# A change to a kernel

A Trainium2 kernel in raw Bass. Each change is traced through the code before it is run; then its result is given, and at the end why.

## The inputs

From the reference program:

~~~python
kernel_name = 'mk_decoder_postln_d2_seqx_r8_98fb0b'
~~~

The reference program's inputs, by name, type and shape:

~~~text
x: float32 [8, 128, 512]
ctx_4096: float32 [8, 128, 512]
mask_1x1xSxS2_ff0: float32 [1, 1, 128, 128]
L0_attn_w_down: float32 [128, 512]
L0_attn_b_down: float32 [128]
L0_attn_w_up: float32 [512, 128]
L0_attn_b_up: float32 [512]
L0_attn_gate1: float32 []
L0_attn_hy_in_w: float32 [552, 128]
L0_attn_hy_conv_w: float32 [288, 1, 7]
L0_attn_hy_conv_b: float32 [288]
L0_attn_hy_dt_bias: float32 [4]
L0_attn_hy_A_log: float32 [4]
L0_attn_hy_D: float32 [4]
L0_attn_hy_fcD_w: float32 [4, 256]
L0_attn_hy_norm_w: float32 [256]
L0_attn_hy_out_w: float32 [128, 256]
L0_xattn_Wq: float32 [1536, 512]
L0_xattn_Wk: float32 [384, 512]
L0_xattn_Wv: float32 [384, 512]
L0_xattn_Wo: float32 [512, 1536]
L0_ffn_gate_w: int32 [512, 1792]
L0_ffn_gate_z: int32 [4, 1792]
L0_ffn_gate_s: float32 [4, 1792]
L0_ffn_up_w: int32 [512, 1792]
L0_ffn_up_z: int32 [4, 1792]
L0_ffn_up_s: float32 [4, 1792]
L0_ffn_down_w: int32 [1792, 512]
L0_ffn_down_z: int32 [14, 512]
L0_ffn_down_s: float32 [14, 512]
L1_attn_w_qkv: float32 [1536, 512]
L1_attn_b_qkv: float32 [1536]
L1_attn_w_out: float32 [512, 512]
L1_attn_b_out: float32 [512]
L1_xattn_Wq: float32 [4096, 512]
L1_xattn_Wk: float32 [1024, 512]
L1_xattn_Wv: float32 [1024, 512]
L1_xattn_Wo: float32 [512, 4096]
L1_xattn_q_norm_w: float32 [128]
L1_xattn_k_norm_w: float32 [128]
L1_ffn_W: float32 [512, 512]
L1_ffn_b: float32 [512]
L1_ffn_A: float32 [8, 16, 512]
L1_ffn_B: float32 [8, 512, 16]
L1_ffn_router_W: float32 [8, 512]
L1_ffn_router_b: float32 [8]
~~~

## The kernel

This version passes the check below. Parts that the changes do not touch are left out, as marked.

~~~python
import itertools
import math
from contextlib import ExitStack
import numpy as np
import concourse.bass as bass
from concourse import mybir
from concourse.alu_op_type import AluOpType as ALU
FP32 = mybir.dt.float32
F32R = mybir.dt.float32r
INT32 = mybir.dt.int32
ACT = mybir.ActivationFunctionType
AX = mybir.AxisListType.X
P = 128
B, S, D = 8, 128, 512
KC = D // P
TOK = B * S
HALF = 512
# ... lines 18 to 22 left out
class Memory:
    def __init__(self, sb):
# ... lines 25 to 29 left out
        self.ident, self.ones = sb("ident", [P, P]), sb("ones", [P, P])
        self.minus_half = sb("minus_half", [P, 32])
        self.stats, self.meanvar = sb("stats", [P, B, 6]), sb("meanvar", [P, B, 2])
        self.var, self.rstd = sb("var", [P, B]), sb("rstd", [P, B])
        self.norm_bank = None
class Late:
    def __init__(self, sb):
        self.q_hi, self.q_lo = (sb("late_" + n, [P, 2, KC, D], F32R) for n in ("q_hi", "q_lo"))
        self.kv_hi, self.kv_lo = (sb("late_" + n, [P, 2, KC, 2 * P], F32R) for n in ("kv_hi", "kv_lo"))
        self.o_hi, self.o_lo = (sb("late_" + n, [P, 2, KC, D], F32R) for n in ("o_hi", "o_lo"))
        self.r_w, self.r_b = sb("late_r_w", [P, KC, B]), sb("late_r_b", [B, B])
        self.raw_o = sb("late_raw_o", [P, KC, D])
        self.bias = self.raw_o[:, 1, :]
class Chain:
    def __init__(self, eng, sem, per=0, turn=0):
        self.eng, self.sem, self.base, self.n, self.per = eng, sem, turn * per, 0, per
    def step(self, ins):
        self.n += 1
        ins.then_inc(self.sem, 1)
        self.eng.wait_ge(self.sem, self.base + self.n)
    def end(self):
        assert self.n == self.per, (self.n, self.per)
def first_q(m):
# ... lines 53 to 58 stand in the diff
    return pe.matmul(out, a_hi, b_lo, start=False, stop=last)
def norm_sems(sem, tag):
    return {n: sem(f"{tag}_{n}") for n in (
            "stats", "aggr", "var", "rstd", "x", "turned", "hi", "lo")}
def norm_vector(dve, m, s, transposed=True):
    for b in range(B):
        dve.bn_stats(m.stats[:, b, :], m.xtok[:, b, :]).then_inc(s["stats"], 1)
    dve.wait_ge(s["stats"], B)
    for b in range(B):
        dve.bn_aggr(m.meanvar[:, b, :], m.stats[:, b, :]).then_inc(s["aggr"], 1)
    dve.wait_ge(s["aggr"], B)
    dve.tensor_scalar(m.var[:, :], m.meanvar[:, :, 1], LN_EPS, None, ALU.add).then_inc(s["var"], 1)
    dve.wait_ge(s["rstd"], 1)
    for b in range(B + 2):
        if b < B:
            dve.tensor_scalar(m.xtok[:, b, :], m.xtok[:, b, :], m.meanvar[:, b, 0:1], m.rstd[:, b:b + 1],
                              ALU.subtract, ALU.mult).then_inc(s["x"], 1)
        if transposed and b >= 2:
            t = b - 2
# ... lines 78 to 83 left out
def norm_tensor(pe, m, s):
    for b in range(B):
# ... lines 86 to 88 left out
        for c in range(KC):
            last = pe.transpose(m.norm_bank[b % 2][:, c * P:(c + 1) * P], m.xtok[:, b, c * P:(c + 1) * P], m.ident[:, :])
# ... lines 91 to 99 left out
L = B
# ... lines 101 to 104 left out
def hydra_stage(nc, m, io, sem):
    with ExitStack() as ctx:
# ... lines 107 to 153 left out
        bank = [pb(f"bank{i}") for i in range(6)]
        skip_bank = pb("skip_bank", L * NH)
        ld = {n: sem("hy_ld_" + n) for n in ("x0", "x1", "gelu", "in", "conv", "small", "up", "ctx", "kv")}
        s = {n: sem("hy_" + n) for n in (
            "ident", "consts", "mid", "mid_act", "wconv", "w_out", "alpha", "alpha_exp", "a_exp", "na", "z_mm",
# ... lines 159 to 163 left out
        with nc.Block() as block:
            @block.sync
            def _(sp_):
# ... lines 167 to 186 left out
            def _(pool):
# ... lines 188 to 200 left out
                pool.memset(m.ident[:, :], 0.0).then_inc(s["ident"], 1)
                pool.wait_ge(s["ident"], 1)
                pool.affine_select(out=m.ident[:, :], in_=m.ident[:, :], compare_op=ALU.not_equal, fill=1.0, base=0,
                                   pattern=[[-1, P]], channel_multiplier=1).then_inc(s["ident"], 1)
# ... lines 205 to 216 left out
            def _(pe):
                def z_and_dt(i, t):
# ... lines 219 to 225 left out
                    pe.matmul(bank[t % 2][:, 0:ZDT], u[:, token(t)], w_zdt[:, :], start=True, stop=True).then_inc(s["z_mm"], 1)
                def conv(i, t):
# ... lines 228 to 231 left out
                    for k in range(first, TAPS):
                        last = pe.matmul(bank[2 + t % 4][:, 0:CONV], u[:, token(t - (TAPS - 1) + k)], w_conv[:, k, :],
                                         start=k == first, stop=k == TAPS - 1)
                    last.then_inc(s["c_mm"], 1)
                def turn_xs(i, t):
# ... lines 237 to 241 left out
                    for c in range(2):
                        last = pe.transpose(bank[t % 2][:, c * P:(c + 1) * P], xbc[:, t, c * P:(c + 1) * P], m.ident[:, :])
# ... lines 244 to 249 left out
                def mixed_sum(i, t):
# ... lines 251 to 254 left out
                    for src in SUMMED:
                        last = pe.matmul(bank[2 + t % 2][:, 0:DIN], m.ident[:, :], prod[n % PRODS][:, src, :], start=src == 0, stop=src == L - 1)
                    last.then_inc(s["y_mm"], 1)
                def turn_y(i, t):
# ... lines 259 to 262 left out
                    for c in range(2):
                        last = pe.transpose(bank[4 + t % 2][:, c * P:(c + 1) * P], yz[:, t % GATED, c * P:(c + 1) * P], m.ident[:, :])
                    last.then_inc(s["y_tr"], 1)
                def project_out(i, t):
                    n = L * i + t
                    pe.wait_ge(s["y_T"], n + 1)
                    if t >= 2:
                        pe.wait_ge(s["u"], n - 1)
                    for c in range(2):
                        last = pe.matmul(bank[t % 2][:, 0:DM], yT[:, t % 2, c, :], w_out[:, c, :], start=c == 0, stop=c == 1)
                    last.then_inc(s["o_mm"], 1)
                def turn_u(i, t):
                    n = L * i + t
                    pe.wait_ge(s["o_out"], n + 1)
                    pe.transpose(bank[t % 2][:, DM:2 * DM], u_tok[:, t % 2, :], m.ident[:, :]).then_inc(s["u_tr"], 1)
                pe.wait_ge(ld["gelu"], 32)
                for h in range(2):
                    pe.wait_ge(ld[f"x{h}"], 16)
                    for c in range(KC):
                        last = pe.matmul(bank[2 + h][:, :], w_down[:, c, :], xT0[:, c, h * HALF:(h + 1) * HALF],
                                         start=c == 0, stop=c == KC - 1)
# ... lines 284 to 289 stand in the diff
                    if i == 0:
                        pe.wait_ge(s["wconv"], 1)
                        pe.wait_ge(s["w_out"], 2)
                    for t in range(L):
                        conv(i, t)
                        if t >= 3:
                            turn_xs(i, t - 3)
                        if t >= 5:
                            skip(i, t - 5)
                    for t in range(L - 3, L):
# ... lines 300 to 310 stand in the diff
                            turn_u(i, t - 4)
                pe.wait_ge(ld["up"], 48)
                for b in range(B):
                    pe.wait_ge(s["mixed"], b // 4 + 1)
                    if b >= 2:
                        pe.wait_ge(s["resid"], b - 1)
                    pe.matmul(bank[2 + b % 2][:, :], hm[:, token(b)], w_up[:, :], start=True, stop=True).then_inc(s["up_mm"], 1)
            @block.scalar
            def _(act):
                def silu_xbc(i, t):
                    act.wait_ge(s["c_out"], L * i + t + 1)
                    act.activation(xbc[:, t, :], xbc[:, t, :], ACT.Silu).then_inc(s["xbc"], 1)
                def out_xsT(i, t):
                    act.wait_ge(s["xs_tr"], L * i + t + 1)
                    act.activation(xsT[:, :, token(t)], bank[t % 2][:, 0:DIN].rearrange("p (c n) -> p c n", c=2), ACT.Copy).then_inc(s["xs_T"], 1)
                def square(i, t):
                    n = L * i + t
                    act.wait_ge(s["yz"], n + 1)
                    if n:
                        act.wait_ge(s["ssq"], n)
                    act.activation(junk[:, :], yz[:, t % GATED, :], ACT.Square, accum_out=ssq[:, t:t + 1]).then_inc(s["ssq"], 1)
                def out_yT(i, t):
# ... lines 333 to 335 left out
                    act.activation(yT[:, t % 2, :, :], bank[4 + t % 2][:, 0:DIN].rearrange("p (c n) -> p c n", c=2), ACT.Copy).then_inc(s["y_T"], 1)
                def out_rows(i, t):
# ... lines 338 to 342 left out
                    act.activation(u_tok[:, t % 2, :], bank[t % 2][:, 0:DM], ACT.Copy, scale=rms[:, t:t + 1]).then_inc(s["o_out"], 1)
                def out_uT(i, t):
                    act.wait_ge(s["u_tr"], L * i + t + 1)
                    act.activation(uT[:, token(t)], bank[t % 2][:, DM:2 * DM], ACT.Copy).then_inc(s["u"], 1)
                for h in range(2):
                    act.wait_ge(s["mid"], h + 1)
                    act.activation(x_mid[:, h * HALF:(h + 1) * HALF], bank[2 + h][:, :], ACT.Gelu, bias=b_down[:, :]).then_inc(s["mid_act"], 1)
# ... lines 350 to 353 left out
                for i in range(LAYERS):
                    for t in range(L):
                        act.wait_ge(s["z_mm"], L * i + t + 1)
                        act.activation(z_act[:, t, :], bank[t % 2][:, 0:DIN], ACT.Silu)
                        act.activation(dt_raw[:, t, :, :].rearrange("p a h -> p (a h)"), bank[t % 2][:, DIN:ZDT], ACT.Copy).then_inc(s["z_out"], 1)
# ... lines 359 to 381 left out
            def _(dve):
                ch = Chain(dve, s["chain"])
                v, e, z, z2, q = sp[2], sp[1], sp[3], sp[4], sp[5]
                def conv_bias(i, t):
                    dve.wait_ge(s["c_mm"], L * i + t + 1)
                    dve.tensor_tensor(xbc[:, t, :], bank[2 + t % 4][:, 0:CONV], conv_b[:, :], ALU.add).then_inc(s["c_out"], 1)
# ... lines 388 to 453 left out
                def gated(i, t):
# ... lines 455 to 459 left out
                    dve.tensor_tensor(yz[:, t % GATED, :], bank[2 + t % 2][:, 0:DIN], z_act[:, t, :], ALU.mult).then_inc(s["yz"], 1)
# ... lines 461 to 512 left out
                for b in range(B):
                    dve.wait_ge(s["up_mm"], b + 1)
                    dve.tensor_tensor(m.xtok[:, b, :], m.xtok[:, b, :], bank[2 + b % 2][:, :], ALU.add).then_inc(s["resid"], 1)
def cross0_stage(nc, m, io, sem):
    G, HD, Q = 4, 96, 4
    ROW, BLOCKS = 32, 3
    FEATS = G * HD
    KEYS = 2 * P
    UNITS = Q * B
# ... lines 522 to 524 left out
    STEPS = UNITS + 4
    with ExitStack() as ctx:
# ... lines 527 to 539 left out
        kT = sb("kT", [P, BLOCKS, B, KEYS])
        v = sb("v", [P, B, 2, FEATS])
        qT = sb("qT", [P, 2, BLOCKS, 2 * P])
        prob = sb("prob", [P, 3, Q, KEYS])
        prT = sb("prT", [P, 2 * Q, P])
        peak, total, inv = (sb(n, [P, 3, Q]) for n in ("peak", "total", "inv"))
        score = pb("score", 4 * HALF)
        score4 = score[:, :].rearrange("p (r n) -> p r n", r=4)
        turn = pb("turn", 2 * HALF)
        pv, rows = pb("pv"), pb("rows")
        m.norm_bank = [pv, rows]
        s = {n: sem("xa0_" + n) for n in (
            "k_hi", "k_lo", "v_hi", "v_lo", "ld_q", "ld_o", "ld_next", "hi", "split_q", "split_o", "pre_mm", "pre_ev", "q_mm", "q",
            "score", "peak", "exp", "inv", "norm", "turn", "prT", "pv", "out_hi", "out_lo", "rows", "add")}
# ... lines 554 to 568 left out
        with nc.Block() as block_:
            @block_.sync
            def _(sp):
# ... lines 572 to 592 left out
            def _(pool):
# ... lines 594 to 623 left out
                for t in range(STEPS):
# ... lines 625 to 627 left out
                    if t < UNITS:
                        pool.wait_ge(s["inv"], t + 1)
                        pool.tensor_tensor(prob[:, t % 3, :, :], prob[:, t % 3, :, :], bc(inv[:, t % 3, :], 2, [P, Q, KEYS]),
# ... lines 631 to 638 left out
            def _(pe):
# ... lines 640 to 649 left out
                def queries(f, out):
                    p = f // 2
                    i, cols = p // 4, slice(p % 4 * 2 * P, (p % 4 + 1) * 2 * P)
                    if f % (2 * 4) == 0:
                        pe.wait_ge(s["split_q"], PIECES_Q * (i + 1))
                    hi, lo = wq(i)
                    for n, j in enumerate(wide_blocks(f)):
                        for c in range(KC):
                            last = three(pe, out[:, n * 2 * P:(n + 1) * 2 * P], block(hi, c, j), block(lo, c, j),
                                         m.xT_hi[:, c, cols], m.xT_lo[:, c, cols], c == 0, c == KC - 1)
                    return last.then_inc(s["q_mm"], 1)
                def turn_first(b):
                    pe.wait_ge(n0["x"], b + 1)
                    if b >= 2:
                        pe.wait_ge(n0["lo"], b - 1)
                    for c in range(KC):
                        last = pe.transpose(m.norm_bank[b % 2][:, c * P:(c + 1) * P], m.xtok[:, b, c * P:(c + 1) * P], m.ident[:, :])
                    last.then_inc(n0["turned"], 1)
                def item(n):
# ... lines 669 to 674 stand in the diff
                    if b >= B - 2:
                        turn_first(b - (B - 2))
                pe.wait_ge(s["k_lo"], KC)
                for n in range(2 * BLOCKS):
                    keys(item(B + n), m.cT_hi, m.cT_lo, n // 2, n % 2).then_inc(s["pre_mm"], 1)
                    turn_first(2 + n)
                for b in range(B):
                    pe.wait_ge(n0["lo"], b + 1)
                    values_of(item(CTX_ITEMS + b)[:, 0:FEATS], m.xT_hi, m.xT_lo, b).then_inc(s["pre_mm"], 1)
                for n in range(2 * BLOCKS):
                    keys(item(CTX_ITEMS + B + n), m.xT_hi, m.xT_lo, n // 2, n % 2).then_inc(s["pre_mm"], 1)
                for f in range(3):
                    queries(f, item(2 * CTX_ITEMS + f))
                def scores(u):
                    i, b = u // B, u % B
                    p = u // 2
                    if u == 0:
                        pe.wait_ge(s["pre_ev"], 2 * CTX_ITEMS)
                    pe.wait_ge(s["q"], 2 * p + 2 if u >= 2 else 3)
                    if u:
                        pe.wait_ge(s["exp"], u)
                    for j in range(BLOCKS):
                        for r in range(G):
                            part = slice(r * ROW, (r + 1) * ROW)
                            last = pe.matmul(score4[:, r, 0:KEYS], qT[part, p % 2, j, (u % 2) * P:(u % 2 + 1) * P], kT[part, j, b, :],
                                             start=j == 0, stop=j == BLOCKS - 1)
                    last.then_inc(s["score"], 1)
                def turned(u):
                    pe.wait_ge(s["norm"], u + 1)
                    if u:
                        pe.wait_ge(s["prT"], u)
                    for r in range(G):
                        for k in range(2):
                            n = 2 * r + k
                            last = pe.transpose(turn[:, n * P:(n + 1) * P], prob[:, u % 3, r, k * P:(k + 1) * P], m.ident[:, :])
                    last.then_inc(s["turn"], 1)
                def values(u):
                    b = u % B
                    pe.wait_ge(s["prT"], u + 1)
# ... lines 714 to 717 left out
                    for j in range(BLOCKS):
                        for k in range(2):
                            for r in range(G):
                                f = r * HD + j * ROW
                                last = pe.matmul(pv[r * ROW:(r + 1) * ROW, j * P:(j + 1) * P], v[:, b, k, f:f + ROW], prT[:, 2 * r + k, :],
                                                 start=k == 0, stop=k == 1)
                    last.then_inc(s["pv"], 1)
                def out_rows(u):
                    i = u // B
                    pe.wait_ge(s["out_lo"], u + 1)
                    pe.wait_ge(s["q"], min(u + 6, FILLS))
                    if u % B == 0:
                        pe.wait_ge(s["split_o"], PIECES_O * (i + 1))
                    if u:
                        pe.wait_ge(s["add"], u)
                    hi, lo = wo(i)
                    for j in range(BLOCKS):
                        cols = slice(j * P, (j + 1) * P)
                        last = three(pe, rows[:, :], out_hi[:, u % 2, cols], out_lo[:, u % 2, cols], hi[:, j, :], lo[:, j, :],
                                     j == 0, j == BLOCKS - 1)
                    last.then_inc(s["rows"], 1)
                def turn_batch(b):
                    u = UNITS - B + b
# ... lines 741 to 750 stand in the diff
                    if 0 <= t - 3 < UNITS:
                        out_rows(t - 3)
                    if 0 <= t - 2 < UNITS:
                        values(t - 2)
                    if t + 3 < FILLS:
                        if t >= 3:
                            pe.wait_ge(s["add"], t - 2)
                        elif t:
                            pe.wait_ge(s["q"], t + 3)
                        else:
                            pe.wait_ge(n0["lo"], B)
                        queries(t + 3, rows[:, :])
            @block_.scalar
            def _(act):
                def evac(n):
                    if n < 2 * CTX_ITEMS:
                        act.wait_ge(s["pre_mm"], n + 1)
                    else:
                        act.wait_ge(s["q_mm"], n - 2 * CTX_ITEMS + 1)
                    return score4[:, n % 4, :]
# ... lines 771 to 800 left out
                for t in range(STEPS):
                    u = t - 2
                    if 0 <= u < UNITS:
                        act.wait_ge(s["turn"], u + 1)
                        if u:
                            act.wait_ge(s["pv"], u)
                        act.activation(prT[:, :, :].rearrange("p h n -> p (h n)"), turn[:, :], ACT.Copy).then_inc(s["prT"], 1)
                    u = t - 4
                    if UNITS - B <= u < UNITS:
                        batch_high(act, m, n1, u % B, pv[:, :])
                    if t < UNITS:
                        act.wait_ge(s["peak"], t + 1)
                        if t >= 3:
                            act.wait_ge(s["turn"], t - 2)
                        for r in range(G):
                            last = act.activation(prob[:, t % 3, r, :], score4[:, r, 0:KEYS], ACT.Exp, bias=peak[:, t % 3, r:r + 1],
                                                  accum_out=total[:, t % 3, r:r + 1])
                        last.then_inc(s["exp"], 1)
                    u = t - 2
                    if 0 <= u < UNITS:
                        act.wait_ge(s["pv"], u + 1)
                        if u >= 2:
                            act.wait_ge(s["rows"], u - 1)
                        act.activation(out_hi[:, u % 2, :], pv[:, 0:BLOCKS * P], ACT.Copy).then_inc(s["out_hi"], 1)
# ... lines 825 to 829 left out
            def _(dve):
# ... lines 831 to 837 left out
                for t in range(STEPS):
                    if t < UNITS:
                        dve.wait_ge(s["score"], t + 1)
                        if t >= 3:
                            dve.wait_ge(s["exp"], t - 2)
                        dve.tensor_reduce(peak[:, t % 3, :], score4[:, :, 0:KEYS], AX, ALU.max, negate=True).then_inc(s["peak"], 1)
                    u = t - 4
                    if UNITS - B <= u < UNITS:
                        batch_low(dve, m, n1, u % B, pv[:, :])
# ... lines 847 to 856 left out
                    if t < UNITS:
                        dve.wait_ge(s["exp"], t + 1)
# ... lines 859 to 862 left out
                    if 0 <= u < UNITS:
# ... lines 864 to 866 left out
                        dve.tensor_tensor(out_lo[:, u % 2, :], pv[:, 0:BLOCKS * P], raw(out_hi[:, u % 2, :]), ALU.subtract).then_inc(s["out_lo"], 1)
# ... lines 868 to 870 left out
def cross1_stage(nc, m, io, sem):
    G, HD, Q = 8, 128, 4
    UNITS = G * B
    QW, KW = Q * HD, 2 * HD
    PIECES_Q, PIECES_KV, PIECES_O = 4, 2, 4
    STEPS = UNITS + 4
    with ExitStack() as ctx:
# ... lines 878 to 893 left out
        qp, kvp, qt, kt, score, turn, mixed, rows = (pb(n) for n in ("qp", "kvp", "qt", "kt", "score", "turn", "mixed", "rows"))
        s = {n: sem("xa1_" + n) for n in (
            "ld_q", "ld_kv", "ld_o", "ld_c", "kv0_hi", "q0_hi", "kv0_lo", "q0_lo", "hi", "split_q", "split_kv", "split_o",
            "nw", "kv_mm", "q_mm", "ksq", "v", "v_lo", "sq", "ssq", "ms", "rs", "qn", "kn", "qk_turn", "kT", "qT", "score", "masked",
            "peak", "exp", "inv", "norm", "turn", "prT", "pr_lo", "pv", "out_hi", "out_lo", "rows", "add")}
        n4 = norm_sems(sem, "n4")
        with nc.Block() as block:
            @block.sync
            def _(sp):
# ... lines 903 to 936 left out
            def _(pool):
# ... lines 938 to 968 left out
                for t in range(STEPS):
# ... lines 970 to 992 left out
            def _(pe):
# ... lines 994 to 1007 left out
                def project_q(u):
# ... lines 1009 to 1014 left out
                    for c in range(KC):
                        if u == 0 and c % 2 == 0:
                            pe.wait_ge(s["q0_lo"], c // 2 + 1)
                        last = three(pe, qp[:, :], m.xT_hi[:, c, cols], m.xT_lo[:, c, cols],
                                     q_hi[:, g % 2, c, :], q_lo[:, g % 2, c, :], c == 0, c == KC - 1)
                    last.then_inc(s["q_mm"], 1)
                def turn_qk(u):
# ... lines 1022 to 1027 left out
                    pe.transpose(kt[:, 0:P], kn[:, :], m.ident[:, :])
                    for h in range(Q):
                        last = pe.transpose(qt[:, h * P:(h + 1) * P], qn[:, h, :], m.ident[:, :])
# ... lines 1031 to 1038 left out
                def turned(u):
# ... lines 1040 to 1042 left out
                    for h in range(Q):
                        last = pe.transpose(turn[:, h * P:(h + 1) * P], prob[:, u % 2, h, :], m.ident[:, :])
                    last.then_inc(s["turn"], 1)
                def values(u):
# ... lines 1047 to 1049 left out
                        pe.wait_ge(s["out_lo"], u)
                    three(pe, mixed[:, :], v_hi[:, u % 3, :], v_lo[:, u % 3, :], pr_hi[:, :, :].rearrange("p h n -> p (h n)"),
                          pr_lo[:, :, :].rearrange("p h n -> p (h n)"), True, True).then_inc(s["pv"], 1)
                def out_rows(u):
                    g = u // B
                    pe.wait_ge(s["out_lo"], u + 1)
                    if u % B == 0:
                        pe.wait_ge(s["split_o"], PIECES_O * (g + 1))
                    if u:
                        pe.wait_ge(s["add"], u)
                    for h in range(Q):
                        last = three(pe, rows[:, :], out_hi[:, u % 2, h, :], out_lo[:, u % 2, h, :],
                                     o_hi[:, g % 2, h, :], o_lo[:, g % 2, h, :], h == 0, h == Q - 1)
                    last.then_inc(s["rows"], 1)
                def turn_batch(u):
                    if u < UNITS - B:
                        return
                    if u == UNITS - B:
                        pe.wait_ge(s["kT"], u + 4)
                    else:
# ... lines 1070 to 1077 stand in the diff
                    if t >= 1:
                        scores(t - 1)
                    if t >= 2:
                        values(t - 2)
                    if t >= 4:
# ... lines 1083 to 1100 stand in the diff
                act.activation(kv_hi[:, 0, :, :], raw_kv[:, :, :], ACT.Copy).then_inc(s["kv0_hi"], 1)
                for i in range(2):
                    act.activation(q_hi[:, 0, 2 * i:2 * i + 2, :], raw_q[:, 2 * i:2 * i + 2, :], ACT.Copy).then_inc(s["q0_hi"], 1)
                act.wait_ge(s["nw"], 1)
                for t in range(STEPS):
                    u = t - 1
                    if 0 <= u < UNITS:
                        act.wait_ge(s["qk_turn"], u + 1)
                        if u:
                            act.wait_ge(s["score"], u)
                        act.activation(kT[:, :], kt[:, 0:P], ACT.Copy, scale=nw2[:, :]).then_inc(s["kT"], 1)
                        act.activation(qT[:, :, :].rearrange("p h n -> p (h n)"), qt[:, :], ACT.Copy).then_inc(s["qT"], 1)
                    if t < UNITS:
                        act.wait_ge(s["kv_mm"], t + 1)
                        if t:
                            act.wait_ge(s["ksq"], t)
                            act.wait_ge(s["ms"], t)
                        act.activation(kn[:, :], kvp[:, 0:HD], ACT.Square, accum_out=ssq[:, Q:Q + 1]).then_inc(s["ksq"], 1)
                        if t >= 3:
                            act.wait_ge(s["pv"], t - 2)
                        act.activation(v_hi[:, t % 3, :], kvp[:, HD:KW], ACT.Copy).then_inc(s["v"], 1)
                    u = t - 2
                    if 0 <= u < UNITS:
                        act.wait_ge(s["turn"], u + 1)
                        if u:
                            act.wait_ge(s["pv"], u)
                        act.activation(pr_hi[:, :, :].rearrange("p h n -> p (h n)"), turn[:, :], ACT.Copy).then_inc(s["prT"], 1)
                    if t < UNITS:
# ... lines 1129 to 1131 left out
                        act.activation(qn[:, :, :].rearrange("p h n -> p (h n)"), qp[:, :], ACT.Square).then_inc(s["sq"], 1)
# ... lines 1133 to 1136 left out
                    if 0 <= u < UNITS:
                        act.wait_ge(s["pv"], u + 1)
# ... lines 1139 to 1142 left out
                    if 0 <= u < UNITS:
# ... lines 1144 to 1147 left out
                        last.then_inc(s["exp"], 1)
            @block.vector
            def _(dve):
# ... lines 1151 to 1158 left out
                for t in range(STEPS):
                    u = t - 2
                    if 0 <= u < UNITS:
                        dve.wait_ge(s["exp"], u + 1)
# ... lines 1163 to 1176 left out
                    if t < UNITS:
                        dve.wait_ge(s["v"], t + 1)
                        if t >= 3:
                            dve.wait_ge(s["pv"], t - 2)
                        dve.tensor_tensor(v_lo[:, t % 3, :], kvp[:, HD:KW], raw(v_hi[:, t % 3, :]), ALU.subtract).then_inc(s["v_lo"], 1)
                    u = t - 2
                    if 0 <= u < UNITS:
                        dve.wait_ge(s["prT"], u + 1)
                        if u:
                            dve.wait_ge(s["pv"], u)
                        dve.tensor_tensor(pr_lo[:, :, :].rearrange("p h n -> p (h n)"), turn[:, :],
# ... lines 1188 to 1199 left out
                    if 0 <= u < UNITS:
                        dve.wait_ge(s["score"], u + 1)
                        if u >= 2:
                            dve.wait_ge(s["turn"], u - 1)
# ... lines 1204 to 1206 left out
                        if u >= 2:
                            dve.wait_ge(s["exp"], u - 1)
# ... lines 1209 to 1212 left out
                    if t < UNITS:
# ... lines 1214 to 1217 left out
                        dve.tensor_tensor(qn[:, :, :], qp[:, :].rearrange("p (h n) -> p h n", h=Q), bc(rs[:, 0:Q], 2, [P, Q, HD]),
# ... lines 1219 to 1244 left out
def ffn0_stage(nc, m, io, sem):
    UNITS = len(TABLE)
    RING = 6
# ... lines 1248 to 1251 left out
    with ExitStack() as ctx:
# ... lines 1253 to 1266 left out
        ring = [pb(f"ring{i}") for i in range(RING)]
        rows = [pb(f"rows{i}") for i in range(2)]
        s = {n: sem("ff_" + n) for n in (
            "ld_even", "ld_odd", "ld_dn", "ld_next", "w_first", "w", "sT_mm", "sT", "grp", "ca", "cd", "sum", "silu", "h", "h_hi", "h_lo",
# ... lines 1271 to 1280 left out
        def by_act(q):
            return 3 * (q // 8) + q % 8 // 2 + 1
# ... lines 1283 to 1286 left out
        with nc.Block() as block:
            @block.sync
            def _(sp):
# ... lines 1290 to 1311 left out
            def _(pool):
# ... lines 1313 to 1350 left out
            def _(pe):
                def group(n, i):
# ... lines 1353 to 1356 left out
                    if q >= RING:
                        if (q - RING) % 8 in (0, 2, 4):
                            pe.wait_ge(s["ca"], by_act(q - RING))
                        else:
                            pe.wait_ge(s["cd"], by_dve(q - RING))
                    elif q == RING - 1:
                        pe.wait_ge(s["sT"], 1)
                    f = slice(k % MT * P, (k % MT + 1) * P)
                    bank = ring[q % RING]
                    pe.matmul(bank[:, :], w[:, T % 3, c, a, f], m.xT_hi[:, c, cols], start=True, stop=False)
                    pe.matmul(bank[:, :], w[:, T % 3, c, a, f], m.xT_lo[:, c, cols], start=False, stop=True).then_inc(s["grp"], 1)
                def out_rows(r):
                    hb, i = r // 4, r % 4
                    p = hb // 2
                    tiles = min(GROUP, TILES - GROUP * p)
                    pe.wait_ge(s["dn_lo"], GROUP * p + tiles)
                    pe.wait_ge(s["h_lo"], first_unit[hb + 1])
                    if r >= 2:
                        pe.wait_ge(s["add"], r - 1)
                    for k in range(tiles):
                        last = three(pe, rows[r % 2][:, :], h_hi[:, hb % 2, k, i * P:(i + 1) * P], h_lo[:, hb % 2, k, i * P:(i + 1) * P],
                                     dn_hi[:, p % 2, k, :], dn_lo[:, p % 2, k, :], k == 0, k == tiles - 1)
                    last.then_inc(s["rows"], 1)
                def turn(b):
                    if b == 0:
                        pe.wait_ge(s["cd"], 5 * UNITS)
                        pe.wait_ge(s["ca"], 3 * UNITS)
                    if b >= BANK:
                        pe.wait_ge(n2["lo"], b - BANK + 1)
# ... lines 1386 to 1391 stand in the diff
                        pe.wait_ge(s["w_first"], KC)
                    elif hb % 2 == 0 and k % MT == 0:
                        pe.wait_ge(s["w"], KC * (hb + k // MT))
                    for i in range(4):
                        group(n, i)
                    for r in mid.get(n, ()):
                        out_rows(r)
                    for i in range(4, 8):
# ... lines 1400 to 1409 stand in the diff
                def part(n, i):
                    act.wait_ge(s["grp"], 8 * n + i + 1)
                    act.activation(acc[:, n % SETS, i // 2, :], ring[(8 * n + i) % RING][:, :], ACT.Copy, scale=column(n, i)).then_inc(s["ca"], 1)
                def high(n):
                    hb, k = TABLE[n]
                    act.wait_ge(s["h"], n + 1)
                    if hb >= 2:
                        act.wait_ge(s["rows"], 4 * (hb - 1))
                    act.activation(h_hi[:, hb % 2, k, :], acc[:, n % SETS, 2, :], ACT.Copy).then_inc(s["h_hi"], 1)
                def down_high(T):
                    p = T // 2
                    if p >= 2:
                        act.wait_ge(s["rows"], 8 * (p - 1))
                    for k in range(MT):
                        act.wait_ge(s["dn_w"], MT * T + k + 1)
                        act.activation(dn_hi[:, p % 2, MT * (T % 2) + k, :], dn_w[:, k, :], ACT.Copy).then_inc(s["dn_hi"], 1)
                act.wait_ge(s["sT_mm"], 1)
                act.activation(sT[:, :, :, :].rearrange("p a c t -> p (a c t)"), ring[RING - 1][:, 0:2 * KC * TILES], ACT.Copy).then_inc(s["sT"], 1)
                act.wait_ge(s["sT"], 1)
# ... lines 1429 to 1442 left out
                for b in range(B):
                    batch_high(act, m, n2, b, ring[b % BANK][:, :])
            @block.vector
            def _(dve):
                def part(n, i):
# ... lines 1448 to 1451 left out
                    else:
                        dve.wait_ge(s["ca"], by_act(8 * n + i - 1))
                    dve.scalar_tensor_tensor(acc[:, n % SETS, slot, :], ring[(8 * n + i) % RING][:, :], column(n, i), acc[:, n % SETS, slot, :],
# ... lines 1455 to 1497 left out
                for b in range(B):
# ... lines 1499 to 1504 left out
                    if b >= 3:
                        batch_low(dve, m, n2, b - 3, ring[(b - 3) % BANK][:, :])
                batch_scale(dve, m, n2, B - 1)
                for b in range(B - 3, B):
                    batch_low(dve, m, n2, b, ring[b % BANK][:, :])
AH = 32
AD = D // AH
HC = P // AD
AC = AH // HC
# ... lines 1514 to 1526 left out
def batch_turn(pe, m, s, b, bank):
    pe.wait_ge(s["x"], b + 1)
    for c in range(KC):
        last = pe.transpose(bank[:, c * P:(c + 1) * P], m.xtok[:, b, c * P:(c + 1) * P], m.ident[:, :])
    last.then_inc(s["turned"], 1)
def batch_high(act, m, s, b, bank):
    act.wait_ge(s["turned"], b + 1)
    act.activation(m.xT_hi[:, :, b * P:(b + 1) * P], bank.rearrange("p (c n) -> p c n", c=KC), ACT.Copy).then_inc(s["hi"], 1)
def batch_low(dve, m, s, b, bank):
    dve.wait_ge(s["hi"], b + 1)
    dve.tensor_tensor(m.xT_lo[:, :, b * P:(b + 1) * P], bank.rearrange("p (c n) -> p c n", c=KC),
                      raw(m.xT_hi[:, :, b * P:(b + 1) * P]), ALU.subtract).then_inc(s["lo"], 1)
def self_stage(nc, m, io, sem):
    UNITS = B * AC
    PAIR = 2 * P
    ROW = 32
    PADDED = AH * ROW
    STEPS = 4 * (B - 1) + 12
    SMALL = 1
    with ExitStack() as ctx:
# ... lines 1547 to 1556 left out
        prT = work[:, :].rearrange("p (a h n) -> p a h n", a=2, h=HC)
        KEYS = AC * 2 * PAIR
        kv = sb("kv", [P, 2, KEYS + 2 * PADDED])
        k_own = kv[:, :, 0:KEYS].rearrange("p a (c n s) -> p a c n s", c=AC, n=2)
        v_pad = kv[:, :, KEYS:KEYS + 2 * PADDED].rearrange("p a (i x) -> p a i x", i=2)
        raw_o = kv[:, 1, 0:KC * D].rearrange("p (c n) -> p c n", c=KC)
        raw_c = kv[:, 0, :].rearrange("p (c n) -> p c n", c=KC)
        qT = sb("qT", [P, 2, AC, PAIR])
# ... lines 1565 to 1572 left out
        score4 = score[:, :].rearrange("p (j n) -> p j n", j=4)
        turn = pb("turn", HC * S)
        pv = pb("pv")
        proj = pb("proj")
        s = {n: sem("sa_" + n) for n in (
            "ld_v", "ld_o", "ld_small", "ld_alibi", "ld_c", "ld_next", "bias_mm", "bias", "q_hi", "q_lo", "k_hi", "k_lo", "v_hi", "v_lo",
            "o_hi", "o_lo", "par", "kb", "zeros", "res", "proj", "q", "qk", "vt", "score", "masked", "peak", "exp", "inv", "norm", "turn", "prT", "pv", "oT_hi", "oT_lo", "rows", "add", "c_hi", "c_lo")}
        n3 = norm_sems(sem, "n3")
        def pair_qk(pe, p, c, q_out, k_out, first=None):
            cols = slice(p * PAIR, (p + 1) * PAIR)
# ... lines 1583 to 1607 left out
        with nc.Block() as block:
            @block.sync
            def _(sp):
# ... lines 1611 to 1622 left out
                sp.wait_ge(s["pv"], UNITS - 2 * AC)
                sp.dma_start(raw_c[:, 2:4, :], ctxT[:, 2:4, :]).then_inc(s["ld_c"], 16)
                sp.wait_ge(s["turn"], UNITS)
# ... lines 1626 to 1628 left out
            def _(pool):
                zeros = kv[:, :, KEYS:KEYS + 2 * PADDED].rearrange("p a (y x) -> p a y x", x=2 * ROW)
# ... lines 1631 to 1635 left out
                for t in range(STEPS):
# ... lines 1637 to 1649 left out
            def _(pe):
                def scores(u):
# ... lines 1652 to 1656 left out
                    for j in range(4):
                        rows = slice(ROW * j, ROW * (j + 1))
                        last = pe.matmul(score4[:, j, 0:PAIR].rearrange("p (n k) -> p n k", n=2),
# ... lines 1660 to 1662 left out
                def turned(u):
                    pe.wait_ge(s["norm"], u + 1)
                    if u:
                        pe.wait_ge(s["prT"], u)
                    for h in range(HC):
                        last = pe.transpose(turn[:, h * P:(h + 1) * P], prob[:, u % 3, h, :], m.ident[:, :])
                    last.then_inc(s["turn"], 1)
                def values(u):
                    b, c = u // AC, u % AC
                    pe.wait_ge(s["prT"], u + 1)
                    pe.wait_ge(s["vt"], b + 1)
                    if u:
                        pe.wait_ge(s["oT_lo"], u)
                    if u >= 8:
                        pe.wait_ge(n3["lo"], (u - 4) // 4)
                    for n in range(2):
                        for j in range(4):
                            h = c * HC + 2 * j + n
                            last = pe.matmul(pv[ROW * j:ROW * (j + 1), 0:P],
                                             v_pad[:, b // 2 % 2, b % 2, h * ROW:(h + 1) * ROW],
                                             prT[:, u % 2, 2 * j + n, :], start=n == 0, stop=n == 1)
                    last.then_inc(s["pv"], 1)
                def out_rows(b):
                    pe.wait_ge(s["oT_lo"], AC * (b + 1))
                    pe.wait_ge(s["o_lo"], 1)
                    for c in range(AC):
                        last = three(pe, proj[:, :], oT_hi[:, b % 2, c, :], oT_lo[:, b % 2, c, :], wo_hi[:, c, :], wo_lo[:, c, :],
# ... lines 1690 to 1695 stand in the diff
                    pe.wait_ge(s["q"], c + 1)
                    pair_qk(pe, 0, c, None, score4[:, c, 0:PAIR], s["k_lo"] if c == 0 else None).then_inc(s["proj"], 1)
                pe.wait_ge(s["v_lo"], 1)
                for i in range(2):
                    batch_v(pe, i, turn[:, i * HALF:(i + 1) * HALF]).then_inc(s["proj"], 1)
                pe.wait_ge(s["qk"], AC)
                pe.wait_ge(s["zeros"], 2)
                for t in range(STEPS):
                    k, p = t % 8, t // 8 + 1
# ... lines 1705 to 1716 stand in the diff
                            pe.wait_ge(s["add"], (t - 8) // 4 + 1)
                        elif k == 4:
                            pe.wait_ge(s["vt"], 2 * p + 1)
                        elif k in (1, 5):
                            pe.wait_ge(s["qk"], 4 * p + c)
                        pair_qk(pe, p, c, proj[:, 0:PAIR], proj[:, PAIR:HALF]).then_inc(s["proj"], 1)
                    if fill and k in (2, 6):
                        pe.wait_ge(s["qk"], 4 * p + (2 if k == 2 else 4))
                        batch_v(pe, 2 * p + (k == 6), proj[:, :]).then_inc(s["proj"], 1)
                    if t >= 7 and k in (3, 7) and (t - 7) // 4 < B:
                        if fill:
                            pe.wait_ge(s["vt"], 2 * p + (1 if k == 3 else 2))
# ... lines 1729 to 1734 stand in the diff
            @block.scalar
            def _(act):
                act.wait_ge(s["bias_mm"], 1)
                act.activation(bias[:, :, :].rearrange("p n c -> p (n c)"), proj[:, 0:3 * AC], ACT.Copy).then_inc(s["bias"], 1)
                for k in range(KC):
                    act.activation(w_hi[:, k, 0:D], raw_q[:, k, :], ACT.Copy).then_inc(s["q_hi"], 1)
                for k in range(KC):
                    act.activation(w_hi[:, k, D:2 * D], raw_k[:, k, :], ACT.Copy).then_inc(s["k_hi"], 1)
                act.wait_ge(s["kb"], 1)
                for c in range(AC):
                    act.wait_ge(s["proj"], c + 1)
                    evac_q(act, 0, c, score4[:, c, 0:PAIR]).then_inc(s["q"], 1)
                for c in range(AC):
                    act.wait_ge(s["proj"], AC + c + 1)
                    evac_k(act, 0, c, score4[:, c, 0:PAIR])
                act.wait_ge(s["ld_o"], 16)
                act.activation(wo_hi[:, :, :], raw_o, ACT.Copy).then_inc(s["o_hi"], 1)
                for i in range(2):
                    act.wait_ge(s["proj"], 2 * AC + i + 1)
                    evac_v(act, i, turn[:, i * HALF:(i + 1) * HALF])
                def evac(t):
# ... lines 1756 to 1759 left out
                    if k in (0, 1, 4, 5):
# ... lines 1761 to 1766 left out
                        evac_q(act, p, c, proj[:, 0:PAIR])
                        evac_k(act, p, c, proj[:, PAIR:HALF])
                    elif k in (2, 6):
                        act.wait_ge(s["proj"], n + 1)
                        if p >= 2:
                            act.wait_ge(s["pv"], 8 * (p - 2) + 4 * (1 + (k == 6)))
                        evac_v(act, 2 * p + (k == 6), proj[:, :])
                for t in range(STEPS):
                    if t >= 11 and (t - 11) % 4 == 0:
                        batch_high(act, m, n3, (t - 11) // 4, pv[:, :])
# ... lines 1777 to 1779 left out
                    if 0 <= u < UNITS:
                        act.wait_ge(s["turn"], u + 1)
                        if u >= 2:
                            act.wait_ge(s["pv"], u - 1)
                        act.activation(prT[:, u % 2, :, :].rearrange("p h n -> p (h n)"), turn[:, :], ACT.Copy).then_inc(s["prT"], 1)
                    u = t - 3
                    if 0 <= u < UNITS:
                        b, c = u // AC, u % AC
                        act.wait_ge(s["pv"], u + 1)
                        if b >= 2:
                            act.wait_ge(s["rows"], b - 1)
                        act.activation(oT_hi[:, b % 2, c, :], pv[:, 0:P], ACT.Identity,
                                       bias=bias[:, 2, c:c + 1]).then_inc(s["oT_hi"], 1)
                    if t < UNITS:
# ... lines 1794 to 1797 left out
                        last.then_inc(s["exp"], 1)
            @block.vector
            def _(dve):
# ... lines 1801 to 1815 left out
                for t in range(STEPS):
                    b = (t - 8) // 4
                    joins = t >= 8 and (t - 8) % 4 == 0 and b < B
                    if t >= 11 and (t - 11) % 4 == 0:
                        batch_low(dve, m, n3, (t - 11) // 4, pv[:, :])
# ... lines 1821 to 1824 left out
                    if t < UNITS:
                        dve.wait_ge(s["score"], t + 1)
                        if t >= 3:
                            dve.wait_ge(s["turn"], t - 2)
                        c = t % AC
                        dve.scalar_tensor_tensor(prob[:, t % 3, :, :].rearrange("p (j n) k -> p j (n k)", n=2), score4[:, :, 0:PAIR],
# ... lines 1831 to 1835 left out
                    if 0 <= u < UNITS:
                        dve.wait_ge(s["exp"], u + 1)
                        dve.reciprocal(inv[:, u % 3, :], total[:, u % 3, :]).then_inc(s["inv"], 1)
                    u = t - 3
                    if 0 <= u < UNITS:
                        b_, c = u // AC, u % AC
                        dve.wait_ge(s["oT_hi"], u + 1)
                        dve.scalar_tensor_tensor(oT_lo[:, b_ % 2, c, :], pv[:, 0:P], bias[:, 2, c:c + 1],
# ... lines 1844 to 1857 left out
def lora_stage(nc, m, io, sem):
    with ExitStack() as ctx:
# ... lines 1860 to 1874 left out
        rows = [pb(f"rows{i}") for i in range(BANKS)]
        small, turned = pb("small"), pb("turned")
        s = {n: sem("lo_" + n) for n in (
            "chain", "q", "logits", "lg", "exp", "wide", "wide_T", "route", "low", "t", "t_hi", "t_lo", "res", "rows", "add", "stored")}
        n5 = norm_sems(sem, "n5")
        with nc.Block() as block:
            @block.sync
            def _(sp):
# ... lines 1883 to 1887 left out
            def _(pool):
# ... lines 1889 to 1893 left out
            def _(pe):
# ... lines 1895 to 1914 left out
                pe.matmul(turned[:, 0:B], wide[:, :, :].rearrange("b e r -> b (e r)"), m.ident[0:B, 0:B], start=True, stop=True).then_inc(s["wide_T"], 1)
# ... lines 1916 to 1920 left out
            def _(act):
                act.wait_ge(s["lg"], 1)
                act.activation(pr[:, :], lg[:, :], ACT.Exp, bias=pk[:, :], accum_out=tot[:, :]).then_inc(s["exp"], 1)
# ... lines 1924 to 1928 left out
            def _(dve):
# ... lines 1930 to 1938 left out
                dve.wait_ge(s["exp"], 1)
# ... lines 1940 to 1989 left out
def kernel(**inputs):
# ... lines 1991 to 1995 left out
    host = {
# ... lines 1997 to 2004 left out
        **{f"{w}_{x}": a[f"L0_ffn_{w}_{x}"] for w in ("gate", "up", "down") for x in "wzs"},
# ... lines 2006 to 2022 left out
~~~

## The check

Each version is built for the chip and then run in the instruction-level simulator with its race detector on. The run must end, and the outputs must be finite and agree with the reference within bounds. A version can fail by a data race, a semaphore race, a deadlock, NaN or inf, wrong values, a read of memory that it has not written, or a refusal by the build. The simulator fills memory that was never written with NaN and refuses most reads of bytes that still belong to an earlier tile. The race detector takes semaphore waits and drains, with what follows from them, as order. Queue order serves between TensorE's matmuls and transposes, except in the row-tile case below; on another engine it does not order a compute instruction's write after an earlier compute instruction's read, whatever the distance. It also counts as data races, when nothing orders them, two engines on one PSUM bank and 32-partition quadrant, reads included; two matmuls from different row tiles of one tiling mode into one bank and quadrant; and two Pool instructions in which different Q7 cores both read or both write the same 16 partitions, the cores being counted from each operand's start partition. A wait on an engine's compute instruction covers its earlier compute instructions. Most reads of SBUF or PSUM bytes last written under another tensor's name are refused, padding included.

## Change 1, to the kernel above

~~~diff
--- before.py
+++ after.py
@@ -53,6 +53,9 @@
     return m.pre[:, 0:KC * D].rearrange("p (c n) -> p c n", c=KC)
 def first_kv(m):
     return m.pre[:, KC * (TOK - 2 * P):KC * TOK].rearrange("p (c n) -> p c n", c=KC)
+def idle_products(pe, m, out, n):
+    for _ in range(n):
+        pe.matmul(out, m.ident[:, :], m.ident[:, :], start=True, stop=True)
 def three(pe, out, a_hi, a_lo, b_hi, b_lo, first, last):
     pe.matmul(out, a_hi, b_hi, start=first, stop=False)
     pe.matmul(out, a_lo, b_hi, start=False, stop=False)
@@ -284,6 +287,7 @@
                     last.then_inc(s["mid"], 1)
                 pe.wait_ge(ld["in"], 48)
                 pe.wait_ge(s["ident"], 2)
+                idle_products(pe, m, bank[0][:, 0:P], 9)
                 for i in range(LAYERS):
                     for t in range(L):
                         z_and_dt(i, t)
@@ -300,11 +304,14 @@
                         turn_xs(i, t)
                     for t in range(L - 5, L):
                         skip(i, t)
+                    idle_products(pe, m, bank[5][:, 0:P], 10)
                     for t in range(L + 4):
                         if t < L:
                             mixed_sum(i, t)
                         if 1 <= t < L + 1:
                             turn_y(i, t - 1)
+                        if L <= t < L + 3:
+                            idle_products(pe, m, bank[2][:, 0:P], 2)
                         if 3 <= t < L + 3:
                             project_out(i, t - 3)
                         if t >= 4:
@@ -669,6 +676,8 @@
                     if n >= 4:
                         pe.wait_ge(s["pre_ev"], n - 3)
                     return score4[:, n % 4, :]
+                spare = score4[:, 0, KEYS:KEYS + P]
+                idle_products(pe, m, turn[:, 0:P], 9)
                 pe.wait_ge(s["v_lo"], 1)
                 for b in range(B):
                     values_of(item(b)[:, 0:FEATS], m.cT_hi, m.cT_lo, b).then_inc(s["pre_mm"], 1)
@@ -741,10 +750,14 @@
                     pe.wait_ge(s["out_lo"], min(u + 2, UNITS))
                     batch_turn(pe, m, n1, b, pv[:, :])
                 for t in range(STEPS):
+                    if t == 1:
+                        idle_products(pe, m, spare, 5)
                     if t < UNITS:
                         scores(t)
                     if 0 <= t - 2 < UNITS:
                         turned(t - 2)
+                    if t >= UNITS:
+                        idle_products(pe, m, spare, (6, 1, 5, 10)[t - UNITS])
                     u = t - 4
                     if UNITS - B <= u < UNITS:
                         turn_batch(u % B)
@@ -1070,8 +1083,11 @@
                         pe.wait_ge(s["kT"], min(u + 4, UNITS))
                         pe.wait_ge(n4["lo"], u - (UNITS - B))
                     batch_turn(pe, m, n4, u % B, kt[:, :])
+                idle_products(pe, m, rows[:, 0:P], 5)
                 for t in range(UNITS):
                     project_kv(t)
+                    if t == 2:
+                        idle_products(pe, m, rows[:, 0:P], 20)
                     if t >= 2:
                         turned(t - 2)
                     project_q(t)
@@ -1083,18 +1099,23 @@
                         turn_batch(t - 4)
                     if t >= 3:
                         out_rows(t - 3)
+                    if t < 3:
+                        idle_products(pe, m, rows[:, 0:P], (12, 9, 6)[t])
                     turn_qk(t)
                 scores(UNITS - 1)
                 out_rows(UNITS - 3)
                 turned(UNITS - 2)
                 turn_batch(UNITS - 4)
                 values(UNITS - 2)
+                idle_products(pe, m, qp[:, 0:P], 9)
                 out_rows(UNITS - 2)
                 turned(UNITS - 1)
                 turn_batch(UNITS - 3)
                 values(UNITS - 1)
+                idle_products(pe, m, qp[:, 0:P], 6)
                 out_rows(UNITS - 1)
                 turn_batch(UNITS - 2)
+                idle_products(pe, m, qp[:, 0:P], 14)
                 turn_batch(UNITS - 1)
             @block.scalar
             def _(act):
@@ -1386,6 +1407,7 @@
                     batch_turn(pe, m, n2, b, ring[b % BANK][:, :])
                 pe.transpose(ring[RING - 1][:, 0:2 * KC * TILES], m.scales[0:2 * KC * TILES, :],
                              m.ident[0:2 * KC * TILES, 0:2 * KC * TILES]).then_inc(s["sT_mm"], 1)
+                idle_products(pe, m, ring[RING - 2][:, 0:P], 7)
                 for n in range(UNITS):
                     hb, k = TABLE[n]
                     if n == 0:
@@ -1400,10 +1422,13 @@
                         group(n, i)
                     for r in end.get(n, ()):
                         out_rows(r)
+                pe.wait_ge(s["ca"], by_act(8 * (UNITS - 1) + 2))
+                idle_products(pe, m, ring[(8 * (UNITS - 1) + 2) % RING][:, 0:P], 12)
                 for b in range(4):
                     turn(b)
                     out_rows(28 + b)
                 for b in range(4, B):
+                    idle_products(pe, m, ring[RING - 1][:, 0:P], (0, 5, 7, 1)[b - 4])
                     turn(b)
             @block.scalar
             def _(act):
@@ -1690,6 +1715,7 @@
                                      c == 0, c == AC - 1)
                     last.then_inc(s["rows"], 1)
                 pe.transpose(proj[:, 0:3 * AC], m.scales[0:3 * AC, :], m.ident[0:3 * AC, 0:3 * AC]).then_inc(s["bias_mm"], 1)
+                idle_products(pe, m, pv[:, 0:P], 5)
                 for c in range(AC):
                     pair_qk(pe, 0, c, score4[:, c, 0:PAIR], None, s["q_lo"] if c == 0 else None).then_inc(s["proj"], 1)
                 for c in range(AC):
@@ -1705,12 +1731,16 @@
                     fill = p < B // 2
                     if t < UNITS:
                         scores(t)
+                    if t == 3 or 25 <= t < STEPS - 5:
+                        idle_products(pe, m, score4[:, 0, PAIR:PAIR + P], 5)
                     if 0 <= t - 2 < UNITS:
                         if t == 2:
                             pe.wait_ge(s["vt"], 2)
                         turned(t - 2)
                     if 0 <= t - 3 < UNITS:
                         values(t - 3)
+                    if t == 1:
+                        idle_products(pe, m, pv[:, 0:P], 10)
                     if fill and k in (0, 1, 4, 5):
                         c = {0: 0, 1: 1, 4: 2, 5: 3}[k]
                         if k == 0 and t >= 8 or k == 4 and t >= 8:
@@ -1729,6 +1759,8 @@
                         else:
                             pe.wait_ge(s["add"], (t - 7) // 4)
                         out_rows((t - 7) // 4)
+                    if t == STEPS - 2:
+                        idle_products(pe, m, score4[:, 0, PAIR:PAIR + P], 10)
                     if t >= 10 and (t - 10) % 4 == 0:
                         pe.wait_ge(s["oT_lo"], min(t - 2, UNITS))
                         batch_turn(pe, m, n3, (t - 10) // 4, pv[:, :])
~~~

### Trace

1. Hunks in order.
- `idle_products(pe, m, out, n)`: new helper, n matmuls of `m.ident` by itself into `out`, each `start=True, stop=True`; no semaphore touched.
- Hydra: 9 into `bank[0]` after the `ident` wait; 10 per layer into `bank[5]` before the mixed loop; 2 each at t = 8, 9, 10 into `bank[2]`.
- Cross0: 9 into `turn[:, 0:P]` at the start; `spare = score4[:, 0, KEYS:KEYS + P]`; 5 into `spare` at t = 1, and 6, 1, 5, 10 at t = 32..35.
- Cross1: 5, then 20, 12, 9, 6 into `rows`; 9, 6, 14 into `qp` in the tail.
- Ffn0: 7 into `ring[4]`; a `ca` wait and 12 into one ring bank; 0, 5, 7, 1 into `ring[5]` in the tail.
- Self: 5 and 10 into `pv`; 5 (t = 3 and 25 up to STEPS-6) and 10 (t = STEPS-2) into `score4[:, 0, PAIR:PAIR + P]`.

2. The helper. Operands are SBUF fp32 [128,128] and the output is 128 fp32 columns in PSUM, so it is legal for TensorE and fits a bank. Because `start=True`, each product clears the has_written bits of the whole 2 KiB bank; an accumulation group open in that bank would be broken. Each call site therefore needs two answers: is a group open there, and is another engine reading that bank. All call sites printed lie between complete groups, since every loop such as `stop=j == BLOCKS - 1` ends before the call. `m.ident` is finished by Pool with `ident` at 2, which the hydra queue waits for first.

3. Hydra `bank[0]`. Before the call PE wrote only `bank[2 + h]`. The first `z_and_dt` writes `bank[0]` later on the same full-array queue. Nothing reads it in between.

4. Hydra `bank[5]`. Last reader in the conv phase is DVE `conv_bias(i, 7)`, on `bank[2 + 7 % 4]` = `bank[5]`. ACT `silu_xbc` waits `c_out` and raises `xbc`. `turn_xs(i, 7)`, issued before the call, reads `xbc[:, 7, ...]`; its waits are left out, but a wait on ACT's silu of that row would place the conv read before. No printed line contradicts this.

5. Hydra `bank[2]` at t = 8. `mixed_sum(i, 6)` wrote `bank[2]`, DVE `gated(i, 6)` reads it and raises `yz`. `turn_y(i, 7)` runs just before and transposes `yz` row `7 % GATED`; its waits are also left out, but a wait on any DVE work at or after `gated(i, 7)` covers `gated(i, 6)`. At t = 9 and 10 no new reader of `bank[2]` appears in print. The later `up` product is on the same queue.

6. Cross0 `turn[:, 0:P]`. The prologue uses `score4`, `pv` and `rows`; printed ACT readers of `turn` wait for `turn` semaphore counts raised by later transposes. No printed reader can be active here.

7. Cross0 `spare` at t = 1. Geometry: `score` has 4*512 fp32 columns, `score4` splits it into r = 0..3 of 512 columns, which is 2 KiB each: one bank per r. KEYS = 256, so `spare` is columns 256..383 of r = 0. It shares no bytes with scores, which use `0:KEYS`. It does share the bank and all four quadrants with them.

8. The question is whether bank 0 has readers when these five products run. PE at t = 0: `scores(0)` waits `pre_ev` and `q` at 3, writes all four banks, and `last.then_inc(s["score"], 1)` sets score to 1. `turned`, `values` and `out_rows` are skipped. Then `t + 3 < FILLS` gives the `else` branch, `pe.wait_ge(n0["lo"], B)`, and `queries(3, rows[:, :])`, which has no further wait since 3 % 8 is not 0. At t = 1 the products come first, before `scores(1)`.

9. DVE at t = 0: `dve.wait_ge(s["score"], t + 1)` then `dve.tensor_reduce(peak[:, t % 3, :], score4[:, :, 0:KEYS], ...)`, a read of all four banks. ACT at t = 0 waits `peak` at 1, then runs four Exp activations that read `score4[:, r, 0:KEYS]`, r = 0 included, and raises `exp` to 1.

10. Is there a wait that puts the products after those reads? The wait that protects the bank is in `scores(u)`: `if u: pe.wait_ge(s["exp"], u)`. For u = 1 it is executed after the five products. The `n0["lo"]` wait was already met: the prologue waited for `n0["lo"]` at b + 1, up to 8, before any score existed, so it says nothing of `peak` or `exp`. Nor can the reads be forced after the products: the increment that releases DVE is on `scores(0)`, issued before them, and the products raise nothing. So TensorE writes to bank 0 are unordered with both the DVE reduction and the ACT Exp on the same quadrants.

11. Does disjoint columns excuse it? No. The Trainium skill, under PSUM, says collisions go by bank and 32-partition quadrant, whatever the address, and the check counts that as a data race. Nor do the three products' worth of `queries` before them help, since elapsed time is not order.

12. Cross0 t = 32. `turned(30)` waits `norm` at 31, which speaks for unit 30; `scores(31)` was issued at t = 31 and its Exp is not covered before `exp` reaches 32. Nothing shown before the six products waits for that: `out_rows(28)` and `values(29)` at t = 31 concern earlier units. The same hole again.

13. Self `score4[:, 0, PAIR:PAIR + P]`. At t = 3 the products directly follow `scores(3)`, which raises `score`; DVE then reads `score4[:, :, 0:PAIR]` in its `scalar_tensor_tensor`. The allocation of `score` is left out; if each j is one 512-column bank, this is the same kind of conflict, later in the run.

14. Cross1. `rows` is first a real output in `out_rows(0)` at t = 3, so the products at t = 0..2 meet no reader. The `qp` products in the tail follow `turn_qk(31)`, whose transpose of `qn` needs DVE's last `qp` read; its waits are left out.

15. Ffn0. The new wait `by_act(8 * (UNITS - 1) + 2)` equals 3*(UNITS-1) + 2, the ACT evacuation of exactly the bank then overwritten, and q + 6 would be past the last group, so that bank is free. `ring[5]` at b >= 5 follows the full `cd` and `ca` waits in `turn(0)`; whether it is also a `ring[b % BANK]` bank depends on BANK, which is left out. Self `pv` at the start and at t = 1 precedes `values(0)` at t = 3 and has no reader.

16. Weighing. The first fault met is in cross0 at t = 1: PE writes in the score bank with no order against DVE's and ACT's reads, on any schedule. It leaves bytes intact, so wrong values would be secondary; no added wait can hang. The forecast is a data race, a PSUM bank conflict.

Verdict before the run: it fails with a data race (chance of passing: 5 in 100).

### Result

The version failed with a data race.

~~~text
PsumBankConflict: PSUM bank conflict (core 0): DVE READ(xa0_score) and the earlier PE WRITE(xa0_score) both use PSUM bank 0, partitions 0-31, and nothing orders them: the earlier instruction is PE instruction #847 and engine DVE is only synchronized with PE instructions through #832.
Prior Instruction I-2232 :  PE Matmult out=[dt.float32@xa0_score_set+256:[[2048, 128], [1, 128]]] in=[dt.float32@ident_set:[[128, 128], [1, 128]], dt.float32@ident_set:[[128, 128], [1, 128]]] start_tensor_calc=True stop_tensor_calc=True tile_size=(128, 128) tile_position=(0, 0) 
Current Instruction I-5428 : DVE TensorReduce wait:S[xa0_score]>=1 out=[dt.float32@xa0_peak_set:[[12, 128], [1, 4]]] in=[dt.float32@xa0_score_set:[[2048, 128], [512, 4], [1, 256]]] op=AluOpType.max axis=AxisListType.X negate=True  update:S[xa0_peak]++1
~~~

## Trying a fix

Step 10 holds: PE #847 is one of the five `spare` products at t = 1 (offset 256, bank 0); DVE, waiting `xa0_score` >= 1, knows PE only through #832. `turn` is idle then. Steps 12 and 13 need `exp` at `UNITS` and, in self, other banks: `pv`, `proj`.

~~~diff
--- before.py
+++ after.py
@@ -752,5 +752,5 @@
                 for t in range(STEPS):
                     if t == 1:
-                        idle_products(pe, m, spare, 5)
+                        idle_products(pe, m, turn[:, 0:P], 5)
                     if t < UNITS:
                         scores(t)
@@ -758,4 +758,5 @@
                         turned(t - 2)
                     if t >= UNITS:
+                        pe.wait_ge(s["exp"], UNITS)
                         idle_products(pe, m, spare, (6, 1, 5, 10)[t - UNITS])
                     u = t - 4
@@ -1732,6 +1733,6 @@
                     if t < UNITS:
                         scores(t)
-                    if t == 3 or 25 <= t < STEPS - 5:
-                        idle_products(pe, m, score4[:, 0, PAIR:PAIR + P], 5)
+                    if t == 3:
+                        idle_products(pe, m, pv[:, 0:P], 5)
                     if 0 <= t - 2 < UNITS:
                         if t == 2:
@@ -1742,4 +1743,7 @@
                     if t == 1:
                         idle_products(pe, m, pv[:, 0:P], 10)
+                    if 25 <= t < STEPS - 5:
+                        pe.wait_ge(s["add"], (t - 8) // 4 + 1)
+                        idle_products(pe, m, proj[:, 0:P], 5)
                     if fill and k in (0, 1, 4, 5):
                         c = {0: 0, 1: 1, 4: 2, 5: 3}[k]
~~~

`turn` has no reader before `turned(0)`, nor self `pv` before `values(0)`. `exp` at 32 closes the last score reads. In self, `add` counts reach 5, 6, 7, each after its `out_rows`, at the place where earlier steps already wait for `add`, so a deadlock is unlikely. The products at `STEPS - 2` follow `norm` at 32. Left-out lines, notably ffn0's `BANK`, remain the main risk of a hidden conflict. Chance of passing: 82 in 100.

The patched version passed the check.

The run confirms that the named conflict is gone and the added waits do not hang; the patched version was not run on a chip. The patch cures the fault. The t = 32 products now wait for unit 31's Exp, and self's later ones come after `values` and an `add` wait. No run tested the self hunks alone. The `STEPS - 2` claim leans on the left-out Pool lines behind `norm`, and the move to `proj` on the left-out lines that raise `add`.

## Why change 1 failed

The rule is in the check's text and in the Trainium skill's page on PSUM: conflicts go by bank and 32-partition quadrant. Before the change, `pe.wait_ge(s["exp"], u)` in `scores` kept PE off the bank until both readers were done, `exp` following the reduction through `peak`. A run on a chip would go wrong where the accesses overlap: the page measures `PSUM_COLLISION` with wrong data in colliding reads (this kernel not run there).

The trace in hindsight. The forecast was right. Step 10 decided it. Step 11's "three products' worth of `queries`" is false: `three` issues three matmuls for each of KC = 4 chunks, twelve per wide block. Step 14's "`turn_qk(31)`" is false: there `UNITS = G * B` is 64, so it is `turn_qk(63)`. The result confirms step 10 at t = 1 for DVE's reduction. Step 12's t = 32 hole and step 13's self conflict are likely, not run; the patched version closes the first with the `exp` wait and the second by moving the products to `pv` and, behind an `add` wait, to `proj`. Steps 4, 5, 14 and 15 leaned on left-out lines, and step 13 on the unseen `score` allocation.

To carry over. When filler matmuls are added to spare columns of a PSUM bank, find every other engine's access, read or write, to that bank in the quadrants that the filler writes. Check that a wait for it stands before the filler on the PE queue, not only in the next real user after it, or that the access itself waits for TensorE work issued at or after the filler.
